# Raw multi-engine kernel: gated residual plus a 2048-step GRU with fp16-split recurrent weights and hand-placed semaphores

A Trainium2 kernel in raw Bass, reviewed for correctness before it was run.

## The reference

~~~python
import numpy as np
import jax
import jax.numpy as jnp
def _softmax(x, axis=-1):
    return jax.nn.softmax(x, axis=axis)
def _gelu(x):
    return jax.nn.gelu(x, approximate=True)
def _silu(x):
    return jax.nn.silu(x)
def _sigmoid(x):
    return jax.nn.sigmoid(x)
def _layernorm(x, axis=-1, eps=1e-05):
    m = jnp.mean(x, axis=axis, keepdims=True)
    v = jnp.var(x, axis=axis, keepdims=True)
    return (x - m) / jnp.sqrt(v + eps)
def _scatter_add(tgt, idx, src, axis=0):
    return tgt.at[idx].add(src)
def _segment_sum(src, seg, n):
    return jax.ops.segment_sum(src, seg, n)
kernel_name = 'mk_cond_resid_d2_seqx_r2_6880ef'
def setup_inputs(seed: int=0):
    np.random.seed(seed)
    _w = jnp.asarray
    def _rec_inputs():
        import jax
        import jax.numpy as jnp
        _rk = jax.random.key(seed)
        x = -0.000125 + 0.9999 * jax.random.normal(jax.random.fold_in(_rk, 1), (2, 2048, 512), jnp.float32)
        _lenS = 2048 - jax.random.randint(jax.random.fold_in(_rk, 7), (2,), 0, max(1, 2048 // 4) + 1, jnp.int32)
        _lenS2 = 2048 - jax.random.randint(jax.random.fold_in(_rk, 8), (2,), 0, max(1, 2048 // 4) + 1, jnp.int32)
        cond_1024 = 0.00782532 + 1.00527 * jax.random.normal(jax.random.fold_in(_rk, 11), (2, 512), jnp.float32)
        return (x, cond_1024)
    x, cond_1024 = _rec_inputs()
    def _L0_cond_setup():
        import jax, jax.numpy as jnp
        import numpy as np
        INV_SQRT2 = 0.7071067811865476
        key = jax.random.key(seed)
        k1, k2, k3, k4 = jax.random.split(key, 4)
        B, N, d = (8, 2048, 512)
        scale = 1.0 / np.sqrt(d)
        return {'v': jax.random.normal(k1, (B, N, d), dtype=jnp.float32), 'q_pool': jax.random.normal(k2, (B, d), dtype=jnp.float32), 'W1': jax.random.normal(k3, (d, d), dtype=jnp.float32) * scale, 'b1': jnp.zeros((d,), dtype=jnp.float32), 'W2': jax.random.normal(k4, (d, d), dtype=jnp.float32) * scale, 'b2': jnp.zeros((d,), dtype=jnp.float32)}
    _L0_cond_all = _L0_cond_setup()
    _L0_cond_in = {k: v for k, v in _L0_cond_all.items() if k in ('W1', 'b1', 'W2', 'b2')}
    del _L0_cond_all
    def _L1_cond_setup():
        import jax, jax.numpy as jnp
        import numpy as np
        B, T, D_IN, V_IN, E = (64, 128, 512, 512, 512)
        key = jax.random.key(seed)
        ks = jax.random.split(key, 16)
        s = 0.01
        return {'video': jax.random.normal(ks[0], (B, V_IN), jnp.float32), 'seq': jax.random.normal(ks[1], (B, T, D_IN), jnp.float32), 'W_z': jax.random.normal(ks[2], (D_IN, E), jnp.float32) * s, 'U_z': jax.random.normal(ks[3], (E, E), jnp.float32) * s, 'C_z': jax.random.normal(ks[4], (V_IN, E), jnp.float32) * s, 'b_z': jnp.zeros((E,), jnp.float32), 'W_r': jax.random.normal(ks[5], (D_IN, E), jnp.float32) * s, 'U_r': jax.random.normal(ks[6], (E, E), jnp.float32) * s, 'C_r': jax.random.normal(ks[7], (V_IN, E), jnp.float32) * s, 'b_r': jnp.zeros((E,), jnp.float32), 'W': jax.random.normal(ks[8], (D_IN, E), jnp.float32) * s, 'U': jax.random.normal(ks[9], (E, E), jnp.float32) * s, 'C': jax.random.normal(ks[10], (V_IN, E), jnp.float32) * s, 'b': jnp.zeros((E,), jnp.float32)}
    _L1_cond_all = _L1_cond_setup()
    _L1_cond_in = {k: v for k, v in _L1_cond_all.items() if k in ('W_z', 'U_z', 'C_z', 'b_z', 'W_r', 'U_r', 'C_r', 'b_r', 'W', 'U', 'C', 'b')}
    del _L1_cond_all
    return {'x': x, 'cond_1024': cond_1024, 'L0_cond_W1': _L0_cond_in['W1'], 'L0_cond_b1': _L0_cond_in['b1'], 'L0_cond_W2': _L0_cond_in['W2'], 'L0_cond_b2': _L0_cond_in['b2'], 'L1_cond_W_z': _L1_cond_in['W_z'], 'L1_cond_U_z': _L1_cond_in['U_z'], 'L1_cond_C_z': _L1_cond_in['C_z'], 'L1_cond_b_z': _L1_cond_in['b_z'], 'L1_cond_W_r': _L1_cond_in['W_r'], 'L1_cond_U_r': _L1_cond_in['U_r'], 'L1_cond_C_r': _L1_cond_in['C_r'], 'L1_cond_b_r': _L1_cond_in['b_r'], 'L1_cond_W': _L1_cond_in['W'], 'L1_cond_U': _L1_cond_in['U'], 'L1_cond_C': _L1_cond_in['C'], 'L1_cond_b': _L1_cond_in['b']}
def reference(x, cond_1024, L0_cond_W1, L0_cond_b1, L0_cond_W2, L0_cond_b2, L1_cond_W_z, L1_cond_U_z, L1_cond_C_z, L1_cond_b_z, L1_cond_W_r, L1_cond_U_r, L1_cond_C_r, L1_cond_b_r, L1_cond_W, L1_cond_U, L1_cond_C, L1_cond_b):
    import jax
    import jax.numpy as jnp
    def _L0_cond_ref(v, q_pool, W1, b1, W2, b2):
        import jax, jax.numpy as jnp
        import numpy as np
        INV_SQRT2 = 0.7071067811865476
        B, N, d = v.shape
        h = jax.nn.silu(q_pool @ W1.T + b1)
        gate = jax.nn.sigmoid(h @ W2.T + b2)[:, None, :]
        levels = int(np.log2(N))
        a = v
        details = []
        for _ in range(levels):
            e, o = (a[:, 0::2], a[:, 1::2])
            details.append((e - o) * INV_SQRT2)
            a = (e + o) * INV_SQRT2
        a = a * gate
        for dc in reversed(details):
            dc = dc * gate
            e = (a + dc) * INV_SQRT2
            o = (a - dc) * INV_SQRT2
            n = e.shape[1]
            a = jnp.stack([e, o], axis=2).reshape(B, 2 * n, d)
        return v + a
    def _L1_cond_ref(video, seq, W_z, U_z, C_z, b_z, W_r, U_r, C_r, b_r, W, U, C, b):
        import jax, jax.numpy as jnp
        import numpy as np
        B, T, D_IN, V_IN, E = (64, 128, 512, 512, 512)
        vz = video @ C_z + b_z
        vr = video @ C_r + b_r
        vh = video @ C + b
        xz = jnp.einsum('btd,de->bte', seq, W_z)
        xr = jnp.einsum('btd,de->bte', seq, W_r)
        xh = jnp.einsum('btd,de->bte', seq, W)
        def step(h, xs):
            xzt, xrt, xht = xs
            z = jax.nn.sigmoid(xzt + h @ U_z + vz)
            r = jax.nn.sigmoid(xrt + h @ U_r + vr)
            hh = jnp.tanh(xht + r * h @ U + vh)
            h_new = (1.0 - z) * h + z * hh
            return (h_new, h_new)
        h0 = jnp.zeros((seq.shape[0], U.shape[0]), seq.dtype)
        xs = (jnp.swapaxes(xz, 0, 1), jnp.swapaxes(xr, 0, 1), jnp.swapaxes(xh, 0, 1))
        _, out_t = jax.lax.scan(step, h0, xs)
        return jnp.swapaxes(out_t, 0, 1)
    x = x + _L0_cond_ref(x, cond_1024, L0_cond_W1, L0_cond_b1, L0_cond_W2, L0_cond_b2)
    x = x + _L1_cond_ref(cond_1024, x, L1_cond_W_z, L1_cond_U_z, L1_cond_C_z, L1_cond_b_z, L1_cond_W_r, L1_cond_U_r, L1_cond_C_r, L1_cond_b_r, L1_cond_W, L1_cond_U, L1_cond_C, L1_cond_b)
    return x
_drawn_inputs = setup_inputs
def setup_inputs(seed=0):
    import zlib
    import numpy as np
    out = dict(_drawn_inputs(seed))
    spreads = {'L0_cond_b1': (0.0, 0.8),
     'L0_cond_b2': (0.0, 0.8),
     'L1_cond_b_z': (0.0, 0.8),
     'L1_cond_b_r': (0.0, 2.0),
     'L1_cond_b': (0.0, 0.285)}
    factors = {'L1_cond_U_z': 8.0,
     'L1_cond_C_z': 5.675,
     'L1_cond_W_r': 8.0,
     'L1_cond_U_r': 44.177,
     'L1_cond_C_r': 8.0,
     'L1_cond_U': 5.69}
    for name, (base, spread) in spreads.items():
        noise = np.random.default_rng([zlib.crc32(name.encode()), seed]).standard_normal(out[name].shape)
        drawn = base * np.exp(spread * noise) if base else spread * noise
        out[name] = jnp.asarray(drawn.astype(out[name].dtype))
    for name, factor in factors.items():
        out[name] = (out[name] * factor).astype(out[name].dtype)
    return out
~~~

## The kernel

A first version; none has passed the check yet.

The wavelet layer scales every coefficient by one gate, so the kernel reduces it to `x * (2 + gate)`. It then runs the GRU in blocks of 64 time steps for both batch rows. Input projections run once per block in fp32. Recurrent products run in fp16, with U and the state each split into a high and a low part scaled by powers of two, so that nearly fp32 precision survives. Five engine programs are ordered by hand-written semaphores, and the state is handed over in two halves so that the next step's r product can start early.

~~~python
from contextlib import ExitStack
import concourse.bass as bass
from concourse import mybir
ALU = mybir.AluOpType
ACT = mybir.ActivationFunctionType
F32 = mybir.dt.float32
F16 = mybir.dt.float16
I32 = mybir.dt.int32
AX_X = mybir.AxisListType.X
RMAX = bass.bass_isa.ReduceOp.max
P = 128
R, Z, H = 0, 1, 2
H_SCALE = 2.0 ** 13
EXP_MASK = 0x7F800000
def gru_kernel(nc, x, cond, W1, b1, W2, b2, W_z, U_z, C_z, b_z, W_r, U_r, C_r, b_r, W, U, C, b, out):
    B, T, D = x.shape
    K = D // P
    S = K * B
    HC = K // 2
    HS = S // 2
    TB = P // B
    NB = T // TB
    UN = 4
    G = 3
    with ExitStack() as ctx:
        def sb(name, shape, dt=F32):
            return ctx.enter_context(nc.sbuf_tensor(name, shape, dt))
        def psum(name):
            return ctx.enter_context(nc.psum_tensor(name, [P, 512], F32))
        def sem(name):
            return ctx.enter_context(nc.semaphore(name))
        ident = sb("ident", [P, P])
        w_in = sb("w_in", [P, G, K, D])
        u_raw = sb("u_raw", [P, G, K, D])
        u_part = sb("u_part", [P, G, 2, K, D], F16)
        c_in = sb("c_in", [P, G, K, D])
        mlp_w = sb("mlp_w", [P, 2, K, D])
        mlp_wT = sb("mlp_wT", [P, 2, K, D])
        condT = sb("condT", [P, K, B])
        bias_in = sb("bias_in", [P, 5, K])
        mlp_pre = sb("mlp_pre", [P, 2, S])
        mlp_tanh = sb("mlp_tanh", [P, 2, S])
        mlp_sig = sb("mlp_sig", [P, 2, S])
        hidden = sb("hidden", [P, S])
        gate2 = sb("gate2", [P, S])
        v_bias = sb("v_bias", [P, G, S])
        u_max = sb("u_max", [P, G])
        u_all = sb("u_all", [P, G])
        u_lim = sb("u_lim", [P, G])
        u_pow = sb("u_pow", [P, G])
        u_inv = sb("u_inv", [P, G])
        u_scale = sb("u_scale", [P, G])
        unscale = sb("unscale", [P, G])
        x_tok = sb("x_tok", [P, D])
        yT = sb("yT", [P, S, TB])
        xp = sb("xp", [P, G, TB, S])
        hist = sb("hist", [P, TB, S])
        oT = sb("oT", [P, S, TB])
        o_tok = sb("o_tok", [P, D])
        h_cur = sb("h_cur", [P, S])
        h_part = sb("h_part", [P, K, 2, B], F16)
        rh = sb("rh", [P, S])
        rh_part = sb("rh_part", [P, K, 2, B], F16)
        pre1 = sb("pre1", [P, G, S])
        pre2 = sb("pre2", [P, G, S])
        th = sb("th", [P, G, S])
        one_minus_z = sb("one_minus_z", [P, S])
        keep = sb("keep", [P, S])
        take = sb("take", [P, S])
        zn = sb("zn", [P, S])
        ps_r, ps_z, ps_h0, ps_h1, ps_t = (psum(f"ps_{n}") for n in ("r", "z", "h0", "h1", "t"))
        ps_p = [psum(f"ps_p{g}") for g in range(G)]
        names = ("ld_misc ld_mlp ld_u ld_c ld_w cst ident0 "
                 "mlp_tr mlp_ev mlp1_mm mlp1_pre mlp1_th mlp1_sig mlp1_h mlp2_mm mlp2_pre mlp2_th mlp2_sig gate_ok "
                 "v_mm v_ok umax_ok uall_ok usc umul uhi u_ok "
                 "x_in x_tr y_ok proj_mm xp_ok o_sum o_tr o_ev out_st "
                 "r_mm z_mm h0_mm h1_mm r_p1 r_p2 r_th z_p1 z_p2 z_th omz_ok keep_ok take_ok "
                 "rh_hi rh_32 rh_ok h0_p1 h0_p2 h0_th h1_p1 h1_p2 h1_th zn0 zn1 hi0 hi1 hn0 hn1 hs0 hs1 copied")
        s = {n: sem("s_" + n) for n in names.split()}
        block = ctx.enter_context(nc.Block())
        chunked = lambda w: w.rearrange("(c p) n -> p c n", p=P)
        UG = (U_r, U_z, U)
        WG = (W_r, W_z, W)
        CG = (C_r, C_z, C)
        ps_h = (ps_h0, ps_h1)
        half = (slice(0, HS), slice(HS, S))
        @block.sync
        def _(sp):
            for k in range(K):
                sp.dma_start(condT[:, k, :], cond[:, k * P:(k + 1) * P].rearrange("b p -> p b"), allow_slow_non_contiguous=True).then_inc(s["ld_misc"], 16)
            for n, v in enumerate((b1, b2, b_r, b_z, b)):
                sp.dma_start(bias_in[:, n, :], v.rearrange("(c p) -> p c", p=P), allow_slow_non_contiguous=True).then_inc(s["ld_misc"], 16)
            for n, w in enumerate((W1, W2)):
                sp.dma_start(mlp_w[:, n], chunked(w)).then_inc(s["ld_mlp"], 16)
            for n, w in enumerate(UG):
                sp.dma_start(u_raw[:, n], chunked(w)).then_inc(s["ld_u"], 16)
            for n, w in enumerate(CG):
                sp.dma_start(c_in[:, n], chunked(w)).then_inc(s["ld_c"], 16)
            for n, w in enumerate(WG):
                sp.dma_start(w_in[:, n], chunked(w)).then_inc(s["ld_w"], 16)
            for bb in range(B):
                sp.dma_start(x_tok[bb * TB:(bb + 1) * TB, :], x[bb, 0:TB, :]).then_inc(s["x_in"], 16)
            with sp.Fori(0, NB - 1) as n:
                v = sp.snap(n + 1)
                sp.wait_ge(s["x_tr"], v)
                for bb in range(B):
                    sp.dma_start(x_tok[bb * TB:(bb + 1) * TB, :],
                                 x[bb].rearrange("(n t) d -> n t d", t=TB)[v]).then_inc(s["x_in"], 16)
                sp.wait_ge(s["o_ev"], v)
                for bb in range(B):
                    sp.dma_start(out[bb].rearrange("(n t) d -> n t d", t=TB)[n],
                                 o_tok[bb * TB:(bb + 1) * TB, :]).then_inc(s["out_st"], 16)
            sp.wait_ge(s["o_ev"], NB)
            for bb in range(B):
                sp.dma_start(out[bb, T - TB:T, :], o_tok[bb * TB:(bb + 1) * TB, :]).then_inc(s["out_st"], 16)
            sp.wait_ge(s["out_st"], 16 * B * NB)
        @block.gpsimd
        def _(pool):
            nc.gpsimd.memset(ident[:, :], 0.0).then_inc(s["ident0"], 1)
            pool.wait_ge(s["ident0"], 1)
            nc.gpsimd.affine_select(out=ident[:, :], in_=ident[:, :], compare_op=ALU.not_equal, fill=1.0,
                                    base=0, pattern=[[-1, P]], channel_multiplier=1).then_inc(s["cst"], 1)
            pool.wait_ge(s["umax_ok"], G)
            nc.gpsimd.partition_all_reduce(u_all[:, :], u_max[:, :], P, RMAX).then_inc(s["uall_ok"], 1)
        @block.tensor
        def _(pe):
            pe.wait_ge(s["cst"], 1)
            pe.wait_ge(s["ld_mlp"], 32)
            for n in range(2):
                for ki in range(K):
                    i = n * K + ki
                    if i >= 2:
                        pe.wait_ge(s["mlp_ev"], i - 1)
                    for ko in range(K):
                        last = nc.tensor.transpose(ps_p[i % 2][:, ko * P:(ko + 1) * P],
                                                   mlp_w[:, n, ko, ki * P:(ki + 1) * P], ident[:, :])
                    last.then_inc(s["mlp_tr"], 1)
            pe.wait_ge(s["ld_misc"], 16 * (5 + K))
            pe.wait_ge(s["mlp_ev"], 2 * K)
            def small_product(bank, col, weight, rhs):
                for m in range(K):
                    for k in range(K):
                        last = nc.tensor.matmul(bank[:, col + m * B:col + (m + 1) * B], weight[:, k, m * P:(m + 1) * P],
                                                rhs[:, k, :], start=(k == 0), stop=(k == K - 1))
                return last
            hid3 = hidden[:, :].rearrange("p (k b) -> p k b", b=B)
            small_product(ps_t, 0, mlp_wT[:, 0], condT).then_inc(s["mlp1_mm"], 1)
            pe.wait_ge(s["mlp1_h"], 1)
            small_product(ps_t, 0, mlp_wT[:, 1], hid3).then_inc(s["mlp2_mm"], 1)
            pe.wait_ge(s["ld_c"], 16 * G)
            for g in range(G):
                last = small_product(ps_p[2], g * S, c_in[:, g], condT)
            last.then_inc(s["v_mm"], 1)
            pe.wait_ge(s["v_ok"], 1)
            pe.wait_ge(s["gate_ok"], 1)
            pe.wait_ge(s["ld_w"], 16 * G)
            pe.wait_ge(s["u_ok"], 2 * G)
            def recurrent(bank, g, m, k, parts, start):
                cols = bank.rearrange("p (m c) -> p m c", c=2 * B)[:, m]
                for part in range(2):
                    last = nc.tensor.matmul(cols, u_part[:, g, part, k, MG[g][m]],
                                            parts[:, k, :, :].rearrange("p a b -> p (a b)"),
                                            start=start and part == 0, stop=False, skip_group_check=True)
                return last
            MG = {g: [slice(m * P, (m + 1) * P) for m in range(K)] for g in range(G)}
            with pe.Fori(0, NB) as n:
                nb = pe.snap(n + 1)
                pe.wait_ge(s["x_in"], pe.snap(nb * (16 * B)))
                pe.wait_ge(s["o_ev"], n)
                for c in range(K):
                    last = nc.tensor.transpose(ps_t[:, c * P:(c + 1) * P], x_tok[:, c * P:(c + 1) * P], ident[:, :])
                last.then_inc(s["x_tr"], 1)
                pe.wait_ge(s["y_ok"], nb)
                for g in range(G):
                    for m in range(K):
                        for k in range(K):
                            last = nc.tensor.matmul(ps_p[g][:, m * P:(m + 1) * P], w_in[:, g, k, m * P:(m + 1) * P],
                                                    yT[:, k * B:(k + 1) * B, :].rearrange("p b t -> p (b t)"),
                                                    start=(k == 0), stop=(k == K - 1))
                    last.then_inc(s["proj_mm"], 1)
                with pe.Fori(0, TB // UN) as j:
                    t0 = pe.snap(n * TB + j * UN)
                    for u in range(UN):
                        t1 = pe.snap(t0 + (u + 1))
                        for k in range(K):
                            if k == 0:
                                pe.wait_ge(s["hs0"], t1)
                            if k == HC:
                                pe.wait_ge(s["hs1"], t1)
                            for m in range(K):
                                last = recurrent(ps_r[:, 0:2 * S], R, m, k, h_part, k == 0 and m == 0)
                        last.then_inc(s["r_mm"], 1)
                        for m in range(K):
                            for k in range(K):
                                last = recurrent(ps_z[:, 0:2 * S], Z, m, k, h_part, k == 0 and m == 0)
                        last.then_inc(s["z_mm"], 1)
                        pe.wait_ge(s["rh_ok"], t1)
                        for hf in range(2):
                            for m in range(HC):
                                for k in range(K):
                                    gm = hf * HC + m
                                    cols = ps_h[hf][:, m * 2 * B:(m + 1) * 2 * B]
                                    for part in range(2):
                                        last = nc.tensor.matmul(
                                            cols, u_part[:, H, part, k, gm * P:(gm + 1) * P],
                                            rh_part[:, k, :, :].rearrange("p a b -> p (a b)"),
                                            start=(m == 0 and k == 0 and part == 0), stop=False, skip_group_check=True)
                            last.then_inc(s[f"h{hf}_mm"], 1)
                pe.wait_ge(s["o_sum"], nb)
                for c in range(K):
                    last = nc.tensor.transpose(ps_t[:, c * P:(c + 1) * P],
                                               oT[:, c * B:(c + 1) * B, :].rearrange("p b t -> p (b t)"), ident[:, :])
                last.then_inc(s["o_tr"], 1)
        @block.scalar
        def _(act):
            for n, nm in enumerate(("mlp1", "mlp2")):
                act.wait_ge(s[nm + "_pre"], 1)
                nc.scalar.activation(mlp_tanh[:, n, :], mlp_pre[:, n, :], ACT.Tanh, scale=0.5).then_inc(s[nm + "_th"], 1)
            act.wait_ge(s["usc"], 1)
            for g in range(G):
                nc.scalar.activation(u_part[:, g, 0], u_raw[:, g], ACT.Copy, scale=u_scale[:, g:g + 1]).then_inc(s["uhi"], 1)
            with act.Fori(0, NB) as n:
                nb = act.snap(n + 1)
                with act.Fori(0, TB // UN) as j:
                    t0 = act.snap(n * TB + j * UN)
                    tl = act.snap(j * UN)
                    for u in range(UN):
                        t1 = act.snap(t0 + (u + 1))
                        act.wait_ge(s["r_p2"], t1)
                        nc.scalar.activation(th[:, R, :], pre2[:, R, :], ACT.Tanh, scale=0.5).then_inc(s["r_th"], 1)
                        act.wait_ge(s["z_p2"], t1)
                        nc.scalar.activation(th[:, Z, :], pre2[:, Z, :], ACT.Tanh, scale=0.5).then_inc(s["z_th"], 1)
                        for hf in range(2):
                            act.wait_ge(s[f"h{hf}_p2"], t1)
                            nc.scalar.activation(th[:, H, half[hf]], pre2[:, H, half[hf]], ACT.Tanh).then_inc(s[f"h{hf}_th"], 1)
                        act.wait_ge(s["hn0"], t1)
                        act.wait_ge(s["hn1"], t1)
                        nc.scalar.activation(hist[:, tl + u, :], h_cur[:, :], ACT.Copy).then_inc(s["copied"], 1)
                act.wait_ge(s["o_tr"], nb)
                act.wait_ge(s["out_st"], act.snap(n * (16 * B)))
                nc.scalar.activation(o_tok[:, :], ps_t[:, :], ACT.Copy).then_inc(s["o_ev"], 1)
        @block.vector
        def _(dve):
            V = nc.vector
            for i in range(2 * K):
                dve.wait_ge(s["mlp_tr"], i + 1)
                V.tensor_copy(mlp_wT[:, i // K, i % K, :], ps_p[i % 2][:, :]).then_inc(s["mlp_ev"], 1)
            dve.wait_ge(s["ld_misc"], 16 * (5 + K))
            def bcast(v):
                return v.unsqueeze(2).broadcast_to([P, K, B])
            for n, nm in enumerate(("mlp1", "mlp2")):
                dve.wait_ge(s[nm + "_mm"], 1)
                V.tensor_tensor(mlp_pre[:, n, :].rearrange("p (k b) -> p k b", b=B),
                                ps_t[:, 0:S].rearrange("p (k b) -> p k b", b=B), bcast(bias_in[:, n, :]),
                                ALU.add).then_inc(s[nm + "_pre"], 1)
                dve.wait_ge(s[nm + "_th"], 1)
                V.tensor_scalar(mlp_sig[:, n, :], mlp_tanh[:, n, :], 0.5, 0.5, ALU.mult, ALU.add).then_inc(s[nm + "_sig"], 1)
                dve.wait_ge(s[nm + "_sig"], 1)
                if n == 0:
                    dve.wait_ge(s["mlp1_pre"], 1)
                    V.tensor_tensor(hidden[:, :], mlp_pre[:, 0, :], mlp_sig[:, 0, :], ALU.mult).then_inc(s["mlp1_h"], 1)
                else:
                    V.tensor_scalar(gate2[:, :], mlp_sig[:, 1, :], 2.0, None, ALU.add).then_inc(s["gate_ok"], 1)
            dve.wait_ge(s["v_mm"], 1)
            for g in range(G):
                last = V.tensor_tensor(v_bias[:, g, :].rearrange("p (k b) -> p k b", b=B),
                                       ps_p[2][:, g * S:(g + 1) * S].rearrange("p (k b) -> p k b", b=B),
                                       bcast(bias_in[:, 2 + g, :]), ALU.add)
            last.then_inc(s["v_ok"], 1)
            dve.wait_ge(s["ld_u"], 16 * G)
            for g in range(G):
                V.tensor_reduce(u_max[:, g:g + 1], u_raw[:, g].rearrange("p k n -> p (k n)"), AX_X, ALU.max,
                                apply_absolute_value=True).then_inc(s["umax_ok"], 1)
            dve.wait_ge(s["uall_ok"], 1)
            V.tensor_scalar(u_lim[:, :], u_all[:, :], 1e-20, 1e20, ALU.max, ALU.min).then_inc(s["umul"], 1)
            dve.wait_ge(s["umul"], 1)
            V.tensor_scalar(u_pow[:, :].bitcast(I32), u_lim[:, :].bitcast(I32), EXP_MASK, None,
                            ALU.bitwise_and).then_inc(s["umul"], 1)
            dve.wait_ge(s["umul"], 2)
            V.tensor_scalar(u_inv[:, :].bitcast(I32), u_pow[:, :].bitcast(I32), EXP_MASK, None,
                            ALU.bitwise_xor).then_inc(s["umul"], 1)
            for g in range(G):
                V.tensor_scalar(unscale[:, g:g + 1], u_pow[:, g:g + 1], 2.0 ** (-28 if g == H else -27), None, ALU.mult)
            dve.wait_ge(s["umul"], 3)
            V.tensor_scalar(u_scale[:, :], u_inv[:, :], 2.0 ** 13, None, ALU.mult).then_inc(s["usc"], 1)
            dve.wait_ge(s["usc"], 1)
            for g in range(G):
                dve.wait_ge(s["uhi"], g + 1)
                V.scalar_tensor_tensor(u_part[:, g, 1].rearrange("p k n -> p (k n)"),
                                       u_raw[:, g].rearrange("p k n -> p (k n)"), u_scale[:, g:g + 1],
                                       u_part[:, g, 0].rearrange("p k n -> p (k n)"), ALU.mult,
                                       ALU.subtract).then_inc(s["u_ok"], 2)
            V.memset(h_cur[:, :], 0.0)
            V.memset(h_part[:, 0:HC], 0.0).then_inc(s["hs0"], 1)
            V.memset(h_part[:, HC:K], 0.0).then_inc(s["hs1"], 1)
            def pre_sum(bank, g, cols, tl, p1, p2, t1):
                v = bank.rearrange("p (m a b) -> p m a b", a=2, b=B)
                w = lambda a: a.rearrange("p (m b) -> p m b", b=B)
                V.scalar_tensor_tensor(w(pre1[:, g, cols]), v[:, :, 0, :], unscale[:, g:g + 1],
                                       w(xp[:, g, tl, cols]), ALU.mult, ALU.add).then_inc(s[p1], 1)
                dve.wait_ge(s[p1], t1)
                V.scalar_tensor_tensor(w(pre2[:, g, cols]), v[:, :, 1, :], unscale[:, g:g + 1],
                                       w(pre1[:, g, cols]), ALU.mult, ALU.add).then_inc(s[p2], 1)
            kb = lambda a: a.rearrange("p (k b) -> p k b", b=B)
            with dve.Fori(0, NB) as n:
                nb = dve.snap(n + 1)
                dve.wait_ge(s["x_tr"], nb)
                for c in range(S):
                    last = V.tensor_scalar(yT[:, c, :], ps_t[:, c * TB:(c + 1) * TB], gate2[:, c:c + 1], None, ALU.mult)
                last.then_inc(s["y_ok"], 1)
                for g in range(G):
                    dve.wait_ge(s["proj_mm"], dve.snap(n * G + (g + 1)))
                    V.tensor_tensor(xp[:, g].rearrange("p t c -> p c t"), ps_p[g][:, :].rearrange("p (c t) -> p c t", t=TB),
                                    v_bias[:, g, :].unsqueeze(2).broadcast_to([P, S, TB]), ALU.add).then_inc(s["xp_ok"], 1)
                xp_count = dve.snap(nb * G)
                with dve.Fori(0, TB // UN) as j:
                    dve.wait_ge(s["xp_ok"], xp_count)
                    t0 = dve.snap(n * TB + j * UN)
                    tj = dve.snap(j * UN)
                    for u in range(UN):
                        t1 = dve.snap(t0 + (u + 1))
                        tl = tj + u
                        dve.wait_ge(s["r_mm"], t1)
                        pre_sum(ps_r[:, 0:2 * S], R, slice(0, S), tl, "r_p1", "r_p2", t1)
                        dve.wait_ge(s["r_th"], t1)
                        V.scalar_tensor_tensor(rh_part[:, :, 0, :], kb(th[:, R, :]), 1.0, kb(h_cur[:, :]),
                                               ALU.add, ALU.mult).then_inc(s["rh_hi"], 1)
                        V.scalar_tensor_tensor(rh[:, :], th[:, R, :], 1.0, h_cur[:, :],
                                               ALU.add, ALU.mult).then_inc(s["rh_32"], 1)
                        dve.wait_ge(s["rh_hi"], t1)
                        dve.wait_ge(s["rh_32"], t1)
                        V.tensor_tensor(rh_part[:, :, 1, :], kb(rh[:, :]), rh_part[:, :, 0, :],
                                        ALU.subtract).then_inc(s["rh_ok"], 1)
                        dve.wait_ge(s["z_mm"], t1)
                        pre_sum(ps_z[:, 0:2 * S], Z, slice(0, S), tl, "z_p1", "z_p2", t1)
                        dve.wait_ge(s["z_th"], t1)
                        V.tensor_scalar(one_minus_z[:, :], th[:, Z, :], -0.5, 0.5, ALU.mult, ALU.add).then_inc(s["omz_ok"], 1)
                        V.tensor_scalar(take[:, :], th[:, Z, :], 0.5 * H_SCALE, 0.5 * H_SCALE, ALU.mult,
                                        ALU.add).then_inc(s["take_ok"], 1)
                        dve.wait_ge(s["omz_ok"], t1)
                        V.tensor_tensor(keep[:, :], one_minus_z[:, :], h_cur[:, :], ALU.mult).then_inc(s["keep_ok"], 1)
                        for hf in range(2):
                            dve.wait_ge(s[f"h{hf}_mm"], t1)
                            pre_sum(ps_h[hf][:, 0:2 * HS], H, half[hf], tl, f"h{hf}_p1", f"h{hf}_p2", t1)
                        dve.wait_ge(s["take_ok"], t1)
                        dve.wait_ge(s["keep_ok"], t1)
                        dve.wait_ge(s["copied"], dve.snap(t1 - 1))
                        for hf in range(2):
                            c, kc = half[hf], slice(hf * HC, (hf + 1) * HC)
                            dve.wait_ge(s[f"h{hf}_th"], t1)
                            V.tensor_tensor(zn[:, c], take[:, c], th[:, H, c], ALU.mult).then_inc(s[f"zn{hf}"], 1)
                            dve.wait_ge(s[f"zn{hf}"], t1)
                            V.tensor_tensor(h_part[:, kc, 0, :], kb(zn[:, c]), kb(keep[:, c]), ALU.add).then_inc(s[f"hi{hf}"], 1)
                            V.tensor_tensor(h_cur[:, c], zn[:, c], keep[:, c], ALU.add).then_inc(s[f"hn{hf}"], 1)
                            dve.wait_ge(s[f"hi{hf}"], t1)
                            dve.wait_ge(s[f"hn{hf}"], t1)
                            V.tensor_tensor(h_part[:, kc, 1, :], kb(h_cur[:, c]), h_part[:, kc, 0, :],
                                            ALU.subtract).then_inc(s[f"hs{hf}"], 1)
                dve.wait_ge(s["copied"], dve.snap(nb * TB))
                V.scalar_tensor_tensor(oT[:, :, :], hist[:, :, :].rearrange("p t c -> p c t"), 1.0 / H_SCALE, yT[:, :, :],
                                       ALU.mult, ALU.add).then_inc(s["o_sum"], 1)
_INS = ["x", "cond_1024", "L0_cond_W1", "L0_cond_b1", "L0_cond_W2", "L0_cond_b2",
        "L1_cond_W_z", "L1_cond_U_z", "L1_cond_C_z", "L1_cond_b_z",
        "L1_cond_W_r", "L1_cond_U_r", "L1_cond_C_r", "L1_cond_b_r",
        "L1_cond_W", "L1_cond_U", "L1_cond_C", "L1_cond_b"]
def kernel(**inputs):
    import numpy as _np
    import concourse.bacc as _bacc
    from concourse import mybir as _mybir
    from concourse.bass_utils import run_bass_kernel_spmd as _run
    nc = _bacc.Bacc("TRN2", target_bir_lowering=False, num_devices=1)
    arrays, args = {}, []
    for name in _INS:
        a = _np.ascontiguousarray(inputs[name])
        arrays[f"in_{name}"] = a
        args.append(nc.dram_tensor(f"in_{name}", a.shape, _mybir.dt.from_np(a.dtype), kind="ExternalInput").ap())
    shape = inputs["x"].shape
    args.append(nc.dram_tensor("out_dram", shape, _mybir.dt.float32, kind="ExternalOutput").ap())
    gru_kernel(nc, *args)
    r = _run(nc, [arrays], core_ids=[0])
    return r.results[0]["out_dram"]
~~~

## The check

The check is the build for the chip, then a run in the instruction-level simulator with its race detector on. The run must end, and the outputs must be finite and agree with the reference within bounds. The ways it can end:

A. it passes
B. a data race: two accesses to the same memory (SBUF, PSUM or DRAM) that nothing orders, a PSUM bank conflict among them
C. a semaphore race: a wait that different increments can meet, or an increment or clear that is not ordered with a wait and can change what the wait sees
D. deadlock or hang: instructions wait on each other for ever, whether the build finds the cycle, the simulator stops, or the run times out
E. NaN or inf turns up in an output or on the way
F. wrong values: finite, but they differ from the reference by more than the check allows
G. a read of memory that was never written or still holds another tile's data, or an access out of bounds
H. the build refuses the kernel: no space, an operand or instruction that the hardware rules do not allow, or a check of the builder such as low-precision accumulation
I. the chip stops the program with an error

## The review, before the run

Sizes are K=4, S=8, TB=64, NB=32, G=3. SBUF use is about 148 KiB per partition. PSUM is exactly eight one-bank tensors. There are 67 semaphores.

**PSUM accumulation.** Four column groups share `ps_r` with k outermost. Only `k == 0 and m == 0` with part 0 sets `start`. The Trainium skill's PSUM page says such a flag clears the written-bits of the whole bank on the quadrants written, and M=128 covers all four quadrants. The first matmul of each other group therefore overwrites, and later ones add. `ps_z` follows the same rule, and so do `ps_h0` and `ps_h1`, each in its own bank. Safe.

**PSUM reuse.**
- `ps_r` and `ps_z` are rewritten only after `hs0`/`hs1` reach t1, which DVE raises after both `pre_sum` reads.
- `ps_h0/1` are rewritten after the next `rh_ok`.
- `ps_t` goes PE, DVE (`y_ok`), PE (`o_tr`), ACT (`o_ev`), and PE waits `o_ev` at n before the next block.
- `ps_p` is rewritten after the next `y_ok`, which follows the `xp` reads on DVE.
- `ps_p[2]` also holds the v products and is protected by `v_ok`.
- No two engines share a bank at once.

**State handoff.** The initial memsets raise `hs0`/`hs1` to 1, and step t waits for t+1. PE may read k=0,1 while DVE writes `h_part` k=2,3; the bytes are disjoint. DVE overwrites `h_part` only after `z_mm`, and `rh_part` only after the previous `h0_mm`/`h1_mm`. `h_cur` is overwritten after `keep_ok`, `rh_32` and `copied >= t1 - 1`. ACT copies it after `hn0` and `hn1`.

**Same-engine reads on DVE.** `pre1`, `rh`, `one_minus_z`, `zn`, `take` and `keep` each have a wait on their own counter. `gate2`, `v_bias` and `yT` are covered through PE (`gate_ok`, `v_ok`, `y_ok`). `unscale` precedes `usc`, which DVE waits on.

**DMA counts.** `ld_misc` gets 9×16 = 144, as waited. `x_in` reaches 32·nb, and the next load waits for `x_tr`. `out_st` is 32·n when ACT waits, because block n's stores need `o_ev` n+1. SP loads tiles 1 to 31 in the loop and stores 0 to 30; the tail stores 31. Every wait is for the full total issued so far, so a partial completion cannot satisfy it.

**Deadlock.** PE issues r and z before waiting on `rh_ok`. DVE does r, rh, z, h0, h1, and ACT uses the same order. Setup order also agrees across the engines. No cycle was found.

**Layouts.** Column c = k·B+b is used alike in `ps_t`, `gate2`, `yT`, `ps_p`, `xp` and `v_bias`. Bias slots 2, 3, 4 are r, z, h. `mlp_wT` holds W transposed. `(r*h) @ U` matches Python's left-to-right precedence.

**Numerics.** Masking leaves u_pow = 2^(e-127), and the xor gives 2/u_pow, so the scale is 2^14/u_pow. Scaled U stays below 2^15, within fp16. State at 2^13 gives 2^27, and `(th + 1) * h` adds one more power, so 2^-27 and 2^-28 are right. All four part products are summed. An estimate of the step Jacobian from these spreads is contracting, so rounding should not grow over 2048 steps.

**Least trusted.** The setup of U deserves the least trust. `EXP_MASK` must reach DVE as a raw bit pattern. The skill's DVE scalar-operand page says bit-vector immediates are raw, but whether the builder encodes a Python int that way is not visible here. If it became the fp32 encoding 0x4EFF0000, the scales would be wrong. In the same area, `then_inc(s["u_ok"], 2)` is an unusual compute increment, although its total of 6 matches `2 * G`. `partition_all_reduce` and the ACT Copy with a pointer scale also depend on builder support. These are acceptance questions; no ordering or count is left open.

A 66%, B 5%, C 3%, D 4%, E 1%, F 8%, G 2%, H 10%, I 1%

Forecast: A.

## The result

The version passed the check.

## Why

The version passed, so nothing in the run picks out one line. No earlier try and no run with a part left out is shown; every broken variant below is reasoned from the code and was not run.

**Shared PSUM bank, k outermost.** In the r product, four column groups of `ps_r` are open at once. `recurrent(ps_r[:, 0:2 * S], R, m, k, h_part, k == 0 and m == 0)` sets `start` on one matmul only. By the Trainium skill's PSUM page, that flag clears the written-bits of the whole bank on the quadrants written, and not the data. The first matmul of each of the groups m=1 to 3 (k=0, part 0) therefore overwrites, and later ones add.

A `start` at k=0 for every m would have cleared m=0's bits, and its k=1 product would have replaced its k=0 sum. The projections do use `start=(k == 0)` per m in one bank. That holds because k is innermost there: each group is finished before the next clear.

**State handed over in halves.** PE waits `s["hs0"]` before k=0 and `s["hs1"]` before k == HC, both for `t1`. The two memsets supply the first count, so step t waits for t+1. PE reads k=0,1 while DVE may still write k=2,3, which are other bytes. Without the second wait, the r matmuls would race with the writes to `h_part`. In the other direction, DVE rewrites `h_part` only after `dve.wait_ge(s["z_mm"], t1)`.

**History copy.** ACT copies `h_cur` after `hn0` and `hn1`. DVE rewrites it after `dve.wait_ge(s["copied"], dve.snap(t1 - 1))`, the count left by the previous step. Waiting for `t1` would deadlock, because ACT's copy of this step comes after the write that DVE would be holding back.

**Block reuse.** `hist` and `yT` have no semaphore of their own for reuse. DVE's read into `oT` raises `o_sum`; PE waits `o_sum` at nb before the next block's `x_tr`, and DVE starts that block on `x_tr`; ACT, which rewrites `hist`, waits `o_tr` at nb first, and PE raises that after its `o_sum` wait. `o_tok` is refilled after `act.wait_ge(s["out_st"], act.snap(n * (16 * B)))`, that is 32n. SP issues block n's stores only after `o_ev` n+1, so 32n is everything issued so far.

**Scales.** Masking gives u_pow = 2^(e-127), and the xor gives 2^(128-e) = 2/u_pow. Times 2^13, the U scale is 2^14/u_pow, and every scaled |U| is below 2^15. The state adds 2^13, hence `-27`. `(th + 1) * h` is twice r·h, hence `-28` for H. It stays at or below 2^14 in fp16. Exchanging those two exponents would halve the r and z recurrent terms and double the H one.

**EXP_MASK.** The review's open question is answered by the pass. An immediate encoded as 0x4EFF0000 would leave `u_scale` and `unscale` no longer reciprocal up to a fixed power of two, and the recurrent sums would be far off.

**Algebra.** Every wavelet coefficient gets the same gate, so the inverse transform returns gate·v, and x + v + gate·v is `x * (2 + gate)`.

The evidence does not settle how close the values lie to the bounds, whether the fp16 low parts are needed, or which waits are redundant.

## On a chip

The simulator pass does not show how the chip's Tanh errors behave when fed back over 2048 steps; the skill's ScalarE pages say the function is a piecewise cubic with a 4-ulp budget, and nothing shown says how the simulator evaluates it. The waits between dependent DVE instructions fit the skill's VectorE page, which reports stale reads without them, but no chip run is shown.

## The review in hindsight

The forecast was right. Two steps that support it are following each PSUM bank from writer to reader and back, and applying the bank-wide clear to `ps_r` with k outermost. The counts for `ld_misc`, `x_in`, `out_st` and `u_ok` were worked with real numbers, and they hold.

The doubt about `EXP_MASK` was fairly placed. It could not be closed from the text, and the review backed it with the skill's statement on raw immediates instead of treating it as a fault.

Three real flaws remain, none of which changed the letter. "SBUF use is about 148 KiB per partition" is about 149,000 bytes, which is nearer 146 KiB before any padding. "An estimate of the step Jacobian from these spreads is contracting" gives no figures, so a reader cannot check it; the pass supports it only as far as the checked inputs go. The reuse of `hist` and of `oT` across blocks was not written out.

## What to carry to other kernels

When several accumulation groups share a PSUM bank, look at the loop order before the flags: with the contraction loop outermost and the groups on disjoint columns of the same quadrants, only the first matmul issued there may carry `start`; with it innermost, so that each group is complete before the next begins, each group may. For a buffer without its own reuse semaphore, trace the chain of waits through the other engines until it reaches the next write. For scaled low-precision splits, multiply out every power of two from operand to unscale, and check that the scaled maximum fits the narrow type.
